# A change to a kernel

A Trainium2 kernel in raw Bass. Each change is traced through the code before it is run; then its result is given, and at the end why.

## The kernel

This version passes the check below. Parts that the changes do not touch are left out, as marked.

~~~python
import concourse.bass as bass
from concourse import mybir
from contextlib import ExitStack
class Tally:
    def __init__(self, sem):
        self.sem, self.n, self.at = sem, 0, None
    def enter(self, i, per):
        self.at = (i, per, self.n)
    def leave(self, trips):
        _, per, start = self.at
        self.n, self.at = start + per * trips, None
    def leave_iteration(self):
        assert self.n - self.at[2] == self.at[1], (self.n - self.at[2], self.at[1])
    def step(self, instruction):
        instruction.then_inc(self.sem, 1)
        self.n += 1
        return self.value()
    def value(self):
        return self.n if self.at is None else self.at[0] * self.at[1] + self.n
def gnn_stack_kernel(nc, A, out):
    f32, bf16, i32, u32, u8 = mybir.dt.float32, mybir.dt.bfloat16, mybir.dt.int32, mybir.dt.uint32, mybir.dt.uint8
    ALU, ACT, AX = mybir.AluOpType, mybir.ActivationFunctionType, mybir.AxisListType
    ds = bass.ds
    N, D = A["x"].shape
    E = A["src"].shape[0]
    P = 128
    TPG, GPC = 4, 8
    TPC = TPG * GPC
    NCH = -(-E // (P * TPC))
    T = NCH * TPC
# ... lines 31 to 33 left out
    NBK = -(-N // P)
    NV = NBK * P
    NG = NCH * GPC
    SPAN = TPG * P
    assert TPG == 4 and NG % 4 == 0
    QS = 4
    TS = 4
    RSLOTS = [24, 15, 15]
    FIRST_SLOT = [16, 0, 0]
    LAG = 12
# ... lines 44 to 49 stand in the diff
    EPS = 1e-5
    LASTROWS = N - (N // P) * P
    FULLB = N // P
    BATCH = [(0, 2), (2, 5)] + [(b, min(b + 5, NBK)) for b in range(5, NBK, 5)]
    NBT = len(BATCH)
    SLOT = {b: e + 1 + b - s for s, e in BATCH for b in range(s, e)}
    AT = {SLOT[b]: b for b in SLOT}
    STEPS = SLOT[NBK - 1] + 3
    NSLOT = 5
    assert NP % NCH == 0 and NCH * TPC * P - E < P and TPC * HEADS == P
    ctx = ExitStack()
    with ctx:
        ctx.enter_context(nc.allow_non_contiguous_dma(reason="columns of a few vectors, and one value for each window"))
        def sb(name, shape, dt=f32):
            return ctx.enter_context(nc.sbuf_tensor(name, shape, dt))
        def sem(name):
            return ctx.enter_context(nc.semaphore(name))
        def dram(name, shape, dt=f32):
            return nc.dram_tensor(name, shape, dt).ap()
        dpad = dram("dst_padded", (EP + 2,), i32)
        drow = dram("dst_in_window", (EP,), bf16)
        penrow_d = dram("open_tiles", (2, NCH, TPC), bf16)
        att0_d = dram("gat_rows", (NV, 132))
        rel_d = dram("relation_rows", (NV * NREL, D))
        gcn_d = dram("gcn_rows", (NV, D))
        kv_d = dram("key_value_rows", (NV, 2 * D))
# ... lines 76 to 79 left out
        numS = sb("sums_transposed", [P, N + SPAN])
        extS = sb("extra_sums_transposed", [8, N + SPAN])
# ... lines 82 to 91 left out
        srcI = sb("src_index", [P, T], i32)
        relI = sb("src_relation_index", [P, T], i32)
# ... lines 94 to 100 left out
        baseI = sb("window_base", [1, NCH * TPC], i32)
        span_baseI = sb("group_span_base", [1, NG], i32)
        tile_offI = sb("tile_offsets_in_span", [1, T], i32)
        nbI = sb("shared_node", [1, NCH], i32)
# ... lines 105 to 110 left out
        qwin = sb("query_window", [P, QS, TPG, 132])
# ... lines 112 to 137 left out
        Wr = sb("relation_weights", [P, NREL, D])
# ... lines 139 to 148 left out
        wecol = sb("edge_weight_columns", [P, 4])
        small = sb("gcn_small", [P, 16])
        pads_sb = Sb[0:1, 0].rearrange("p t j -> p (t j)")[:, 0:1 + P].bitcast(i32)
        iota_pi = sb("partition_int", [P, 1], i32)
        ones_f = sb("ones", [P, P])
        headmask = sb("head_mask", [P, HEADS])
        sel_deg = M2s[0:8, :]
# ... lines 156 to 161 stand in the diff
        assert at_part + NV <= RSLOTS[1] * TPG * 2 * D and RSLOTS[0] * TPG * 132 <= RSLOTS[1] * TPG * 2 * D
        lrows = ring[:, 0:at_dinv].rearrange("p (t w) -> p t w", w=D)
        dinvT = ring[:, at_dinv:at_stage]
        stage = ring[:, at_stage:at_part]
# ... lines 166 to 171 stand in the diff
                           for a, n in ((0, 6), (6, 2), (8, 8)))
        offsets_f = msg[0:1, 0].rearrange("p t d -> p (t d)")[:, 0:T]
        tmpA = msg[:, 1, :, :]
        tmpB = msg[:, 0, :, :]
        basisW = prod[:, 1, :].rearrange("p (b d) -> p b d", d=D)
        wqT = ST[:, 0, 0:2 * P].rearrange("p (q d) -> p q d", d=P)
        blkT = msg[:, 1, 0:2, :]
        iota_i = hrow[:, 0, :].bitcast(i32)
# ... lines 180 to 183 left out
        window_row = qwin[0:1].rearrange("p s t w -> p (s t w)")
        tile_f, span_f = (window_row[:, a:a + n] for a, n in ((0, T), (T, NG)))
# ... lines 186 to 192 left out
        NU = [ctx.enter_context(nc.psum_tensor(f"NU{i}", [P, 512], f32)) for i in range(2)]
# ... lines 194 to 197 left out
        names = """query_pads_stored tstored0 tstored1 tstored2 tstored3 tstored4 staged_odd part_ready ext_zeroed edge_ready
# ... lines 199 to 201 left out
            dve act_own pool_own
            k_used ex_used ex_ready rows_used
            drow_in0 drow_in1 st_ready expand_done prod_done qwe_kept
            alpha_ready xT_ready scans_ready rows_ready rowscan_ready cols_ready M_ready MT_ready am_ready
            delta_ready fac_psum ident_ready wprep_done we_ready r0_ready tab_kept rescaled gsum_done lin_used p_ready fac_ready msg_ready s_ready nu_ready nu_used factors_ready
            zeroed stats_ready sqrt_done norm_ready h_row hT_psum hT_block tab_psum staged stored0 stored1
# ... lines 208 to 217 stand in the diff
        SBASE = [0, 4 * NG, 5 * NG, NG, 2 * NG, 3 * NG]
        KV, QUERY = (4, 6), (5, 7)
        TABW = [133, NREL * D, D, D] + 2 * [2 * D, 132]
        GROUPS = [[5] * 5, [1] * NBK, [5, 5, 5, 5, 3, 2], [5, 5, 5, 5, 3, 2]] + 4 * [[2] * 12 + [1]]
        PARTS = [2, 1, 1, 1] + 4 * [1]
        STAGE_AT = [0, 0, 0, 0] + 2 * [0, NSLOT * 2 * 2 * D]
        STORE, TOTAL, OF_BLOCK = [], [], []
        count = [0] * NSLOT
        for n in range(8):
            slots = min(NSLOT, 4096 // (TABW[n] * GROUPS[n][0]))
            b0, groups, of = 0, [], {}
            for gi, m in enumerate(GROUPS[n]):
                slot = gi % slots
                of.update({b: gi for b in range(b0, b0 + m)})
                groups.append((slot, b0, m, count[slot]))
                count[slot] += 16 * PARTS[n]
# ... lines 234 to 237 left out
            TOTAL.append(list(count))
        STG = [0, NBK, 2 * NBK] + [3 * NBK] + [n * NBK + (NBK + 1) // 2 for n in range(3, 7)]
        CH = [(q, min(q + 512, NV)) for q in range(0, NV, 512)]
        NCHK = len(CH)
        def staged_rows(n, b):
            slot, b0, m, before = STORE[n][OF_BLOCK[n][b]]
            at = STAGE_AT[n] + (slot * GROUPS[n][0] + b - b0) * TABW[n]
            return stage[:, at:at + TABW[n]], slot, before
        block = ctx.enter_context(nc.Block())
        ATT = [dict(k=0, H=1, table=att0_d, width=132, win=q0_d, ww=4, v0=0),
# ... lines 248 to 253 stand in the diff
        def in_slot(s, ring_size):
            return s // ring_size + 1
        def landed(k, s):
            slot = s % RSLOTS[k]
            before = sum(-(-(NG - slot) // RSLOTS[j]) for j in range(k) if slot < RSLOTS[j])
            return 16 * TPG * (before + in_slot(s, RSLOTS[k]))
        def rows_of(a, s):
            rows = ring[:, 0:RSLOTS[a["k"]] * TPG * a["width"]].rearrange("p (t w) -> p t w", w=a["width"])
            at = TPG * ((s + FIRST_SLOT[a["k"]]) % RSLOTS[a["k"]])
            return rows[:, at:at + TPG, :]
# ... lines 264 to 268 left out
        def load_values(engine, at, name, n, top):
            held = [engine.alloc_register(f"{name}_{t}") for t in range(n)]
            engine.load(held, at)
            return [engine.snap(r, donate=True, min_val=0, max_val=top) for r in held]
        @block.sync
        def _(sp):
# ... lines 275 to 283 left out
            for name, to in (("src", src_in.bitcast(i32)), ("edge_type_8", type_in.bitcast(i32)), ("edge_weight", ew_in)):
# ... lines 285 to 288 left out
                sp.dma_start(to[rows:rows + 1, NCH - 1, 0:E - full - rows * P],
                             A[name][full + rows * P:E].unsqueeze(0)).then_inc(S["edges_loaded"], 16)
            sp.wait_ge(S["dst_copied"], 16)
            sp.wait_ge(S["pads_stored"], 32)
            for j in range(3):
                v = dpad[j:j + EP].rearrange("(c t p) -> t c p", t=TPC, p=P)
                for h in range(HEADS):
                    sp.dma_start(dst3[j].bitcast(i32)[TPC * h:TPC * h + TPC], v).then_inc(S["dst_loaded"], 16)
            bv = dpad[1:EP + 1].rearrange("(c t p) -> t c p", t=TPC, p=P)
            sp.dma_start(base_col.bitcast(i32), bv[:, :, 0]).then_inc(S["dst_loaded"], 16)
            sp.dma_start(baseI[:], dpad[1:EP + 1].rearrange("(g q) -> g q", q=P)[:, 0].unsqueeze(0)).then_inc(S["dst_loaded"], 16)
            sp.dma_start(nbI[:], dpad[0:EP].rearrange("(c q) -> c q", q=TPC * P)[:, 0].unsqueeze(0)).then_inc(S["dst_loaded"], 16)
            def store_tables(n, parts):
                for slot, b0, m, _ in STORE[n]:
# ... lines 303 to 307 left out
                    at = STAGE_AT[n] + slot * GROUPS[n][0] * TABW[n]
                    rows = stage[:, at:at + m * TABW[n]].rearrange("p (b w) -> p b w", w=TABW[n])
                    for table, width, off in parts:
                        sp.dma_start(table[b0 * P:(b0 + m) * P, :].rearrange("(b p) d -> p b d", p=P),
                                     rows[:, :, off:off + width]).then_inc(S[f"tstored{slot}"], 16)
            def tables_stored(n):
                for slot in range(NSLOT):
                    sp.wait_ge(S[f"tstored{slot}"], TOTAL[n][slot])
            def attention_inputs(a):
                b, k = att_base(a), a["k"]
                row = 4 * a["ww"]
                win = a["win"].rearrange("n w -> (n w)").bitcast(u8)
                sp.wait_ge(S["offsets_ready"], 1 if k == 0 else 2)
                sp.wait_ge(S["spans_ready"], 1)
                def row_inputs(s):
# ... lines 323 to 325 left out
                    sp.dma_start(drow_sb[:, half, :], drow[s * TPG * P:(s + 2) * TPG * P].unsqueeze(0).broadcast_to([P, 2 * TPG * P])
# ... lines 327 to 329 left out
                for s in range(NG):
                    if s % 2 == 0 and s + 4 < NG:
                        row_inputs(s + 4)
                    bases = load_values(sp, baseI[0:1, TPG * s:TPG * s + TPG], f"base_{k}_{s}", TPG, 4 * a["ww"] * N)
                    if s >= QS:
                        sp.wait_ge(S["expand_done"], b + s - QS + 1)
                    for t in range(TPG):
                        sp.dma_start(qwin[:, s % QS, t, 0:a["ww"]].bitcast(u8),
                                     win[ds(bases[t], P * row)].rearrange("(p w) -> p w", w=row)).then_inc(qwin_in[s % QS], 16)
# ... lines 339 to 343 left out
            sp.dma_start(penrow_d[1].rearrange("c t -> t c"), prefB[0:TPC, :, 0]).then_inc(S["pen_stored"], 16)
            sp.wait_ge(S["pen_stored"], 16)
            sp.wait_ge(S["stored1"], 16)
            for h in range(HEADS):
                sp.dma_start(penF_row[:, :, h, 1:TPC + 1], penrow_d[0:1]).then_inc(S["pen_loaded"], 16)
                sp.dma_start(penB_in[:, :, h, 0:TPC - 1], penrow_d[1:2, :, 0:TPC - 1]).then_inc(S["pen_loaded"], 16)
            sp.wait_ge(S["stored0"], 16)
# ... lines 351 to 359 stand in the diff
                tables_stored(QUERY[j])
                attention_inputs(ATT[1 + j])
            for b0, b1 in ((0, 6), (6, 12), (12, 18), (18, 22), (22, FULLB)):
                sp.wait_ge(S["xo_ready"], b1)
                sp.dma_start(out[b0 * P:b1 * P, :].rearrange("(b p) d -> p b d", p=P), xN[:, b0:b1, :]).then_inc(S["out_stored0"], 16)
            sp.wait_ge(S["xo_ready"], NBK)
            sp.dma_start(out[FULLB * P:N, :], xN[0:LASTROWS, FULLB, :]).then_inc(S["out_stored0"], 16)
            sp.wait_ge(S["out_stored0"], 16 * 6)
        @block.gpsimd
        def _(pool):
# ... lines 370 to 373 left out
            for to in (src_in.bitcast(i32), type_in.bitcast(i32), ew_in):
# ... lines 375 to 391 left out
            def attention_gathers(n, a):
                for slot in range(NSLOT):
                    pool.wait_ge(S[f"tstored{slot}"], TOTAL[n][slot])
                slots = RSLOTS[a["k"]]
                for s in range(NG):
                    if a["k"] == 0 and s == slots - FIRST_SLOT[0]:
                        pool.wait_ge(S["prep_done"], 1)
                    if a["k"] and s == at_stage // (TPG * a["width"]):
                        for slot in range(NSLOT):
                            pool.wait_ge(S[f"tstored{slot}"], TOTAL[n + 1][slot])
                    if s >= slots:
                        pool.wait_ge(S["msg_ready"], att_base(a) + s - slots + 1)
                    for t in range(TPG):
                        pool.indirect_dma_start(
                            out=rows_of(a, s)[:, t, :], out_offset=None, in_=a["table"],
                            in_offset=bass.IndirectOffsetOnAxis(ap=srcI[:, TPG * s + t:TPG * s + t + 1].bitcast(u32), axis=0)
                        ).then_inc(gathered[s % slots], 16)
            def linear_gathers(n, p):
# ... lines 410 to 423 stand in the diff
                    m = b1 - b0
                    part = edge_part[:, b0:b1, :]
                    own.step(pool.tensor_tensor(
                        part.rearrange("p b (h d) -> p b h d", h=HEADS),
                        WeB[j][:].rearrange("p (h d) -> p h d", h=HEADS).unsqueeze(1).broadcast_to([P, m, HEADS, HD]),
                        exN2[:, b0:b1, 0:4].unsqueeze(3).broadcast_to([P, m, HEADS, HD]), ALU.mult))
                    pool.wait_ge(own.sem, own.value())
                    last = pool.tensor_tensor(part, part, brow[:, 1 + j, :].unsqueeze(1).broadcast_to([P, m, D]), ALU.add)
                    if j == 1:
                        own.step(last)
                        pool.wait_ge(own.sem, own.value())
# ... lines 435 to 439 left out
            pool.memset(numS[:, 0:NV], 0.0).then_inc(S["zeroed"], 1)
            linear_gathers(1, LIN[0])
            pool.wait_ge(S["deg_psum"], 13)
            pool.memset(extS[:, 0:NV], 0.0).then_inc(S["ext_zeroed"], 1)
            linear_gathers(2, LIN[1])
            linear_gathers(3, LIN[2])
            pool.wait_ge(S["hT_all"], 2 * NCHK)
            pool.memset(numS[:, 0:NV], 0.0).then_inc(S["zeroed"], 1)
# ... lines 448 to 450 left out
            pool.memset(extS[:, 0:NV], 0.0).then_inc(S["ext_zeroed"], 1)
            pool.wait_ge(S["fin_psum"], 4 * NBK)
            pool.memset(numS[:, 0:NV], 0.0).then_inc(S["zeroed"], 1)
# ... lines 454 to 456 left out
        def _(act):
            own = Tally(S["act_own"])
            act.wait_ge(S["consts_ready"], 1)
            act.dma_start(dpad[0:1].unsqueeze(0), pads_sb[0:1, 0:1]).then_inc(S["pads_stored"], 16)
            act.dma_start(dpad[E + 1:EP + 2].unsqueeze(0), pads_sb[0:1, 1:EP + 2 - E]).then_inc(S["pads_stored"], 16)
# ... lines 462 to 465 left out
            load(acol[:, 0:1], A["L0_gnn_a_t"].unsqueeze(1))
            load(acol[:, 1:2], A["L0_gnn_a_s"].unsqueeze(1))
            load(g1nat, A["L2_gnn_W1"])
            load(g2nat, A["L2_gnn_W2"])
            for q in range(2):
                for m, x in enumerate("kvq"):
                    load(Rq[q][:, m * D:(m + 1) * D], A[f"L3_gnn_W{x}{q + 1}"])
                    load(bq[q][:, m * D:(m + 1) * D], A[f"L3_gnn_b{x}{q + 1}"].unsqueeze(0).broadcast_to([P, D]))
                load(Wsk[q][:], A[f"L3_gnn_Ws{q + 1}"])
                load(wecol[:, q:q + 1], A[f"L3_gnn_We{q + 1}"].rearrange("a d -> d a"))
                load(wecol[:, 2 + q:3 + q], A[f"L3_gnn_bq{q + 1}"].unsqueeze(1))
                load(brow[:, 1 + q, :], A[f"L3_gnn_bs{q + 1}"].unsqueeze(0).broadcast_to([P, D]))
                load(WeB[q][:], A[f"L3_gnn_We{q + 1}"].broadcast_to([P, D]))
            load(basisW, A["L1_gnn_weight"].rearrange("b i o -> i b o"))
            load(wcomp[:], A["L1_gnn_w_comp"].rearrange("r b -> (r b)").unsqueeze(0).broadcast_to([P, NREL * NBASE]))
            load(rootW[:], A["L1_gnn_root_weight"])
            load(brow[:, 0, :], A["L1_gnn_bias"].unsqueeze(0).broadcast_to([P, D]))
            for m, name in enumerate(("b1", "g1", "be1", "b2", "g2", "be2")):
                load(gcol[:, m:m + 1], A[f"L2_gnn_{name}"].unsqueeze(1))
            act.wait_ge(S["consts_ready"], 5)
            fill = pe8[:].rearrange("p k a t -> p (k a t)")
            act.dma_start(q0_d[NV:NP, :], fill[0:NP - NV, 0:4]).then_inc(S["query_pads_stored"], 16)
            act.dma_start(q_d[NV:NP, :], fill[0:NP - NV, 0:132]).then_inc(S["query_pads_stored"], 16)
# ... lines 489 to 515 left out
            def stage_table(b, n):
                to, slot, before = staged_rows(n, b)
                act.wait_ge(S["tab_psum"], NBK * n + b + 1)
                act.wait_ge(S[f"tstored{slot}"], before)
                if n == 0:
                    act.copy(to[:, 0:132], QXf[b % 2][:, 0:132]).then_inc(S["tab_kept"], 1)
                elif n == 1:
                    act.copy(to, QXf[b % 2][:, 0:NREL * D]).then_inc(S["staged"], 1)
# ... lines 524 to 536 left out
            def attention(a):
                k, b, cb, H = a["k"], att_base(a), a["k"] * NCH, a["H"]
                L3 = k > 0
                def targets(s):
                    half = s // 2 % 2
                    if s % 2 == 0:
                        act.wait_ge(S[f"drow_in{half}"], 16 * (k * (NG // 4) + s // 4 + 1))
                    q = s % 2 * TPG * P
                    own.step(act.activation(STa[:, s % 2, :], drow_sb[:, half, q:q + TPG * P], ACT.Square, bias=neg_iota_p[:]))
                    act.wait_ge(own.sem, own.value())
                    act.activation(onehot_of(k, s), STa[:, s % 2, :], ACT.Relu, bias=1.0, scale=-1.0
                                   ).then_inc(S["st_ready"], 1)
                def edge_terms(s):
                    act.wait_ge(S["expand_done"], b + s + 1)
                    if L3:
                        g = s % GPC
                        act.wait_ge(S["k_used"], (k - 1) * NG + s + 1)
                        act.copy(qwe[:, s // GPC % 2, :, TPG * g:TPG * (g + 1)].rearrange("p h t -> p t h"),
# ... lines 555 to 563 left out
                def edge_onehots(s):
# ... lines 565 to 573 left out
                    act.wait_ge(own.sem, own.value())
# ... lines 575 to 577 left out
                for s in range(NG + LAG - 2):
                    if s < NG:
                        edge_terms(s)
                    if s + TS < NG:
                        targets(s + TS)
                    c, r = divmod(s - GPC, GPC)
                    if r == 2 and 0 <= c < NCH:
                        exponentials(c)
                    if 0 <= s + 2 - LAG < NG:
                        edge_onehots(s + 2 - LAG)
            norm_tables(0, 0)
            attention(ATT[0])
            act.wait_ge(S["deg_ready"], 1)
            act.activation(dinvN[:, 0:NBK], exN[:, 0:NBK, 2], ACT.Sqrt, bias=1.0).then_inc(S["deg_sqrt"], 1)
            norm_tables(1, 1)
            for j in range(13):
# ... lines 594 to 600 stand in the diff
                               ).then_inc(S["gsum_ready"], 1)
                act.wait_ge(S["gsum_psum"], 2 * j + 2)
                act.activation(small[:, 4:5], MTB[:, 1:2], ACT.Sqrt, bias=eps_t[:], scale=1.0 / (N * D)).then_inc(S["gsqrt_done"], 1)
                act.wait_ge(S["gsq_ready"], 2 * j + 2)
            def graph_rows(q):
                w = slice(*CH[q])
                act.activation(hT[:, w], numT[:, w], ACT.Relu, bias=small[:, 7:8], scale=small[:, 6:7]).then_inc(S["hT_all"], 1)
            graph_norm(0)
            for q in range(2):
                graph_rows(q)
            for q in range(NCHK):
                for b in range(CH[q][0] // P, CH[q][1] // P):
                    if b % 2 == 0:
# ... lines 614 to 619 stand in the diff
            norm_tables(3, 4)
            attention(ATT[1])
            for b in range(NBK):
                turned(b, 4)
            attention(ATT[2])
        @block.vector
        def _(dve):
            d = Tally(S["dve"])
            def then(ins):
                dve.wait_ge(d.sem, d.step(ins))
# ... lines 630 to 634 left out
            dve.tensor_scalar(neg_iota_p[:], small[:, 15:16], -1.0, None, ALU.mult)
# ... lines 636 to 642 left out
            dve.tensor_copy(src_in, src_in.bitcast(i32)).then_inc(S["src_ready"], 1)
            dve.tensor_copy(type_in, type_in.bitcast(i32)).then_inc(S["src_ready"], 1)
            dve.wait_ge(S["weights_in1"], 16 * NWEIGHTS)
            for q in range(2):
                dve.tensor_scalar(hrow[:, q, :], ones_f[:], wecol[:, 2 + q:3 + q], None, ALU.mult)
                dve.tensor_scalar(WeH8[q][:, 4:8], headmask[:], wecol[:, q:q + 1], None, ALU.mult).then_inc(S["we_ready"], 1)
            for q in range(NBASE):
                for r in range(NREL):
                    co = wcomp[:, NBASE * r + q:NBASE * r + q + 1]
                    if q == 0:
                        last = dve.tensor_scalar(Wr[:, r, :], basisW[:, 0, :], co, None, ALU.mult)
                    else:
                        last = dve.scalar_tensor_tensor(Wr[:, r, :], basisW[:, q, :], co, Wr[:, r, :], ALU.mult, ALU.add)
                then(last)
            dve.wait_ge(S["lanesT_ready"], 3)
            then(dve.tensor_copy(srcI[:, 0:T], MID[:, 0:T]))
            dve.scalar_tensor_tensor(relI[:, 0:T], srcI[:, 0:T], float(NREL), MTB[:, 0:T], ALU.mult, ALU.add)
# ... lines 660 to 662 left out
            dve.tensor_scalar(R0[:, 131:132], R0[:, 130:131], 0.2, None, ALU.mult).then_inc(S["r0_ready"], 1)
# ... lines 664 to 671 left out
            def batch_factors(j, m):
# ... lines 673 to 675 left out
                dve.scalar_tensor_tensor(nbias[:, s:e], mv[:, s:e, 0], -1.0, rstd[:, s:e], ALU.mult, ALU.mult
# ... lines 677 to 685 left out
            def kept_rows(b):
                to, slot, before = staged_rows(0, b)
# ... lines 688 to 690 left out
            def stage_table(b, n):
                to, slot, before = staged_rows(n, b)
                dve.wait_ge(S["tab_psum"], NBK * n + b + 1)
                dve.wait_ge(S[f"tstored{slot}"], before)
                if n == 3:
                    dve.tensor_scalar(to, QXf[b % 2][:, 0:D], dinvN[:, b:b + 1], None, ALU.mult).then_inc(S["staged_odd"], 1)
                else:
                    j, at = (n - 4) // 2, (n - 4) % 2 * 2 * D
                    tt(to, QXf[(b + (n in QUERY)) % 2][:, 0:TABW[n]], bq[j][:, at:at + TABW[n]], ALU.add).then_inc(S["staged"], 1)
            def new_rows(b, f):
                xb = xN[:, b, :]
                dve.wait_ge(S["fin_psum"], NBK * f + b + 1)
                o = NU[b % 2][:, 0:P]
                if f == 0:
                    dve.scalar_tensor_tensor(tmpA[:, b % 2, :], wx[:, b, :], exN2[:, b, 1:2], o, ALU.mult, ALU.add
                                             ).then_inc(S["fin_used"], 1)
                    dve.wait_ge(S["fin_used"], b + 1)
                    then(dve.scalar_tensor_tensor(xb, tmpA[:, b % 2, :], exN2[:, b, 3:4], xb, ALU.mult, ALU.add))
# ... lines 709 to 734 left out
            def attention(a):
# ... lines 736 to 738 left out
                kb = (k - 1) * NG
                ex = 8 if L3 else 3
                for slot in range(NSLOT):
                    dve.wait_ge(S[f"tstored{slot}"], TOTAL[((0,) + QUERY)[k]][slot])
# ... lines 743 to 747 left out
                def products(s):
                    dve.wait_ge(S["expand_done"], b + s + 1)
                    dve.wait_ge(gathered[s % RSLOTS[k]], landed(k, s))
                    tt(prod[:, s % 2, :].rearrange("p (t w) -> p t w", w=D), QX[s % 2][:, :, 0:D],
                       rows_of(a, s)[:, :, 0:D], ALU.mult).then_inc(S["k_used"], 1)
                def head_sums(s):
                    g = s % GPC
                    dve.wait_ge(S["k_used"], kb + s + 1)
# ... lines 756 to 758 left out
                def add_sums(s):
                    if s % 4 == 0:
                        held["base"] = load_values(dve, span_baseI[0:1, s:s + 4], f"span_{k}_{s}", 4, N)
                    w = ds(held["base"][s % 4], SPAN)
                    dve.wait_ge(S["nu_ready"], b + s + 1)
                    if s % GPC == 0:
                        dve.wait_ge(S["rescaled"], cb + s // GPC + 1)
                    elif not L3 or s + LAG >= NG:
                        dve.wait_ge(S["ex_used"], b + s)
                    tt(numS[:, w], numS[:, w], NU[s % 2][:], ALU.add).then_inc(S["nu_used"], 1)
                    dve.wait_ge(S["ex_ready"], b + s + 1)
                    tt(extS[0:ex, w], extS[0:ex, w], MTB[0:ex, 0:SPAN], ALU.add).then_inc(S["ex_used"], 1)
                def messages(s):
                    g = s % GPC
                    v = rows_of(a, s)[:, :, a["v0"]:a["v0"] + D].rearrange("p t (h d) -> p t h d", h=H)
                    f = pe8[:, s // GPC % 2, 0:H, TPG * g:TPG * g + TPG].rearrange("p h t -> p t h").unsqueeze(3).broadcast_to([P, TPG, H, D // H])
                    if L3:
                        last = tt(msg[:, s % 2].rearrange("p t (h d) -> p t h d", h=H), v, f, ALU.mult)
                    else:
                        for t in range(TPG):
                            last = dve.tensor_scalar(msg[:, s % 2, t, :], v[:, t, 0, :],
                                                     pe8[:, s // GPC % 2, 0, TPG * g + t:TPG * g + t + 1], None, ALU.mult)
# ... lines 781 to 783 left out
                def scores(c):
                    if L3:
                        dve.wait_ge(S["qwe_kept"], kb + GPC * c + GPC)
                        then(tt(am[:], qwe[:, c % 2], ewP[:, c * TPC:(c + 1) * TPC].unsqueeze(1).broadcast_to([P, HEADS, TPC]), ALU.mult))
                        tt(alpha[:], am[:], alphax[:], ALU.add).then_inc(S["alpha_ready"], 1)
                    else:
                        dve.wait_ge(S["expand_done"], b + GPC * c + GPC)
                        for g in range(GPC):
                            dve.wait_ge(gathered[(GPC * c + g) % RSLOTS[k]], landed(k, GPC * c + g))
                        qx = self_scores(c)
                        at = (GPC * c + FIRST_SLOT[k]) % RSLOTS[k] * TPG
                        rows = ring[:, 0:RSLOTS[k] * TPG * 132].rearrange("p (t w) -> p t w", w=132)
                        then(tt(qwe[:, 0, 0, :], rows[:, at:at + TPC, D], qx[:, :, 0], ALU.add))
                        then(dve.scalar_tensor_tensor(alpha[:, 0, :], qwe[:, 0, 0, :], 0.2, qwe[:, 0, 0, :], ALU.mult, ALU.max))
# ... lines 798 to 821 left out
                def below_maxima(c):
# ... lines 823 to 830 left out
                    mnew = MID[0:1, 0:LN].rearrange("p (h t) -> p h t", h=HEADS)[:, 0:H, 0].unsqueeze(1).broadcast_to([1, 2, H])
                    then(tt(dl, rin[:, 0:H, 0].unsqueeze(1).broadcast_to([1, 2, H]), mnew, ALU.subtract))
                    dve.tensor_scalar(delta_feat[:].rearrange("p (h d) -> p h d", h=H),
                                      dl[:, 0, :].unsqueeze(2).broadcast_to([1, H, D // H]),
                                      cont_row[:, c:c + 1], None, ALU.mult)
                    dve.tensor_scalar((delta_ext3 if L3 else delta_ext0)[:, 0:2 * H].rearrange("p (a h) -> p a h", h=H), dl,
                                      cont_row[:, c:c + 1], None, ALU.mult).then_inc(S["delta_ready"], 1)
                    dve.tensor_copy(rin[:, 0:HEADS, 0:1], SF[:, 0:HEADS, TPC:TPC + 1])
                def factors(c):
                    dve.wait_ge(S["p_ready"], cb + c + 1)
                    if L3:
                        tt(pe8[:, c % 2, HEADS:2 * HEADS, :], pe8[:, c % 2, 0:HEADS, :],
                           ewP[:, c * TPC:(c + 1) * TPC].unsqueeze(1).broadcast_to([P, HEADS, TPC]), ALU.mult)
                    else:
                        tt(pe8[:, c % 2, 1, :], pe8[:, c % 2, 1, :], startP[:, c * TPC:(c + 1) * TPC], ALU.mult)
                def rescale(c):
                    shared, = load_values(dve, nbI[0:1, c:c + 1], f"shared_{k}_{c}", 1, N)
                    dve.wait_ge(S["fac_ready"], cb + c + 1)
                    if c:
                        dve.wait_ge(S["ex_used"], b + GPC * c)
                    w = ds(shared, 1)
                    dve.tensor_scalar(numT[:, w], numT[:, w], facs[:, 0:1], None, ALU.mult)
                    dve.tensor_scalar(extT[0:ex, w], extT[0:ex, w], facs[0:ex, 1:2], None, ALU.mult).then_inc(S["rescaled"], 1)
                FIRST = {0: scores, 1: row_scans, 2: below_maxima}
                SECOND = {0: tile_scans, 1: segment_maxima, 2: factors, LAG - GPC: rescale}
                for s in range(last_step):
                    c, r = divmod(s - GPC, GPC)
                    if L3 and 0 <= s - 1 < NG:
                        head_sums(s - 1)
                    if 0 <= s - 1 - LAG < NG:
                        add_sums(s - 1 - LAG)
                    if L3 and s < NG:
# ... lines 863 to 865 left out
                    if 0 <= s + 1 - LAG < NG:
# ... lines 867 to 869 left out
                dve.wait_ge(S["ex_used"], b + NG)
            def linear(p):
                for slot in range(NSLOT):
                    dve.wait_ge(S[f"tstored{slot}"], TOTAL[1 + p["k"]][slot])
# ... lines 874 to 876 left out
                def onehots(k):
                    K = NG * p["k"] + k
                    if k >= GPC:
                        dve.wait_ge(S["rows_used"], K - GPC + 1)
                    tt(Sl[:, k % GPC], iota_j[:].unsqueeze(1).broadcast_to([P, TPG, P]),
                       dstP[:, TPG * k:TPG * k + TPG].unsqueeze(2).broadcast_to([P, TPG, P]),
# ... lines 883 to 885 left out
                for k in range(NG):
                    K = NG * p["k"] + k
                    if k + AHEAD < NG:
                        onehots(k + AHEAD)
                    if p["k"] == 0 and k % GPC == 0:
                        c = k // GPC
# ... lines 892 to 894 left out
                    if k % 4 == 0:
                        held["base"] = load_values(dve, span_baseI[0:1, k:k + 4], f"lin_span_{K}", 4, N)
                    dve.wait_ge(S["rows_used"], K + 1)
                    if k:
                        dve.wait_ge(S["lin_used"], K)
                    w = ds(held["base"][k % 4], SPAN)
                    tt(numS[:, w], numS[:, w], NU[k % 2][:], ALU.add).then_inc(S["lin_used"], 1)
                dve.wait_ge(S["lin_used"], NG * (p["k"] + 1))
# ... lines 903 to 910 left out
            i3 = [x.bitcast(i32) for x in dst3]
            then(tt(dst_rel, i3[1][0:TPC], base_col.bitcast(i32).unsqueeze(2).broadcast_to([TPC, NCH, P]), ALU.subtract))
# ... lines 913 to 916 left out
            dve.tensor_scalar(cont_row[:], dst3[0][0:1, :, 0], -1.0, 1.0, ALU.mult, ALU.add).then_inc(S["lanes_ready"], 1)
            dve.tensor_scalar(fpen[:], dst3[0], -BIG, None, ALU.mult)
            then(dve.tensor_scalar(bpen[:, :, ::-1], dst3[2], -BIG, None, ALU.mult))
            for c in range(NCH):
                dve.tensor_tensor_scan(prefF[:, c, :], ones_f[:], fpen[:, c, :], 0.0, ALU.mult, ALU.add)
                last = dve.tensor_tensor_scan(prefB[:, c, ::-1], ones_f[:], bpen[:, c, :], 0.0, ALU.mult, ALU.add)
            last.then_inc(S["lanes_ready"], 1)
            then(dve.tensor_copy(tile_f, baseI[:]))
            dve.tensor_scalar(baseI[:], tile_f, 4.0 * ATT[0]["ww"], None, ALU.mult).then_inc(S["offsets_ready"], 1)
# ... lines 926 to 928 left out
            then(tt(tf, tf, span_f.unsqueeze(2).broadcast_to([1, NG, TPG]), ALU.subtract))
# ... lines 930 to 932 left out
            dve.tensor_copy(dstP[:], NU[0][:, 0:T])
            dve.tensor_copy(startP[:], NU[1][:, 0:T]).then_inc(S["idx_ready"], 1)
# ... lines 935 to 940 left out
            dve.memset(done_mark[:], 0.0).then_inc(S["numT_ready"], 1)
            extras()
            dve.tensor_copy(offsets_f, baseI[:]).then_inc(S["offsets_read"], 1)
            dve.wait_ge(S["offsets_read"], 1)
            dve.tensor_scalar(baseI[:], offsets_f, float(ATT[1]["ww"] // ATT[0]["ww"]), None, ALU.mult).then_inc(S["offsets_ready"], 1)
            dve.tensor_copy(sel_deg, ident[0:8, 2:3].broadcast_to([8, P])).then_inc(S["deg_ready"], 1)
            then(dve.tensor_scalar(exN2[:, 0:NBK, 0], exN[:, 0:NBK, 0], 0.0, None, ALU.is_equal))
            then(tt(exN2[:, 0:NBK, 1], exN[:, 0:NBK, 1], exN2[:, 0:NBK, 0], ALU.add))
            then(tt(exN2[:, 0:NBK, 2], exN[:, 0:NBK, 0], exN2[:, 0:NBK, 1], ALU.add))
# ... lines 950 to 957 stand in the diff
                for q in range(NCHK):
                    dve.wait_ge(S["gcn_pre_psum"], NCHK * j + q + 1)
                    w = slice(*CH[q])
                    tt(numS[:, w], QXf[q % 2][:, 0:CH[q][1] - CH[q][0]], dinvT[:, w], ALU.mult).then_inc(S["gcn_pre_used"], 1)
                linear(LIN[1 + j])
                tt(numS[:, N:NV], numS[:, N:NV], dinvT[:, N:NV], ALU.mult)
                dve.scalar_tensor_tensor(numT[:, 0:N], numT[:, 0:N], 1.0, dinvT[:, 0:N], ALU.mult, ALU.mult,
# ... lines 965 to 967 left out
                dve.scalar_tensor_tensor(small[:, 1:2], bc, float(N), small[:, 0:1], ALU.mult, ALU.add
                                         ).then_inc(S["gsum_done"], 1)
                dve.wait_ge(S["gsum_psum"], 2 * j + 1)
                dve.scalar_tensor_tensor(small[:, 2:3], MTB[:, 0:1], -1.0 / (N * D), bc, ALU.mult, ALU.add).then_inc(S["gsq_ready"], 1)
                dve.wait_ge(S["gsqrt_done"], j + 1)
                then(dve.reciprocal(small[:, 5:6], small[:, 4:5]))
                then(tt(small[:, 6:7], small[:, 5:6], gc, ALU.mult))
                dve.scalar_tensor_tensor(small[:, 7:8], small[:, 2:3], small[:, 6:7], bec, ALU.mult, ALU.add
# ... lines 976 to 985 left out
            def scaled_rows(b, j):
# ... lines 987 to 989 left out
                rden = exN2[:, b, 4:8].unsqueeze(2).broadcast_to([P, HEADS, HD])
                tt(tmpA[:, b % 4, :].rearrange("p (h d) -> p h d", h=HEADS),
                   NU[b % 2][:, 0:P].rearrange("p (h d) -> p h d", h=HEADS), rden, ALU.mult)
# ... lines 993 to 1001 left out
            for j in range(2):
                attention(ATT[1 + j])
                dve.memset(done_mark[:], 0.0).then_inc(S["numT_ready"], 1)
# ... lines 1005 to 1007 left out
                tt(exN2[:, 0:NBK, 0:4], exN[:, 0:NBK, 4:8], exN2[:, 0:NBK, 4:8], ALU.mult).then_inc(S["part_ready"], 1)
# ... lines 1009 to 1018 left out
        def _(pe):
            I = ident
            def mm(o, l, r, start=True, stop=True):
                return pe.matmul(o, l, r, start=start, stop=stop)
# ... lines 1023 to 1032 left out
            mm(QXf[1][:, 3 * D:3 * D + 1], W1nat, acol[:, 0:1])
            mm(QXf[1][:, 3 * D + 1:3 * D + 2], W2nat, acol[:, 1:2])
# ... lines 1035 to 1039 left out
            for q in range(2):
                mm(QXf[0][:, 512 + 4 * q:516 + 4 * q], wqT[:, q, :], WeH8[q][:, 4:8])
                last = mm(QXf[0][:, 520 + 4 * q:524 + 4 * q], hrow[:, q, :], WeH8[q][:, 4:8])
# ... lines 1043 to 1051 left out
            def table_block(b, m, n):
                k = (b + (n in QUERY)) % 2
                if n == 3:
                    pe.wait_ge(S["hT_all"], b * P // 512 + 1)
# ... lines 1056 to 1062 left out
                if n == 0:
                    last = mm(QXf[k][:, 0:132], h, R0[:])
                elif n == 1:
                    w = Wr[:].rearrange("p r d -> p (r d)")
                    mm(QXf[k][:, 0:512], h, w[:, 0:512])
                    last = mm(QXf[k][:, 512:1024], h, w[:, 512:1024])
                elif n in (2, 3):
                    last = mm(QXf[k][:, 0:D], h, (G1T, G2T)[n - 2][:])
                else:
                    j, at = (n - 4) // 2, (n - 4) % 2 * 2 * D
                    last = mm(QXf[k][:, 0:TABW[n]], h, Rq[j][:, at:at + TABW[n]])
                last.then_inc(S["tab_psum"], 1)
            def finish_block(b, f):
                if b == 0:
                    if f < 2 or f > 2:
                        pe.wait_ge(S["numT_ready"], (1, 2, None, 3, 4)[f])
                if f == 2:
                    pe.wait_ge(S["hT_all"], NCHK + b * P // 512 + 1)
# ... lines 1081 to 1083 left out
                o = NU[b % 2][:, 0:P]
                if f == 1:
                    mm(o, numT[:, w], I[:], stop=False)
                    last = mm(o, hT[:, w], rootW[:], start=False)
                else:
                    last = pe.transpose(o, hT[:, w] if f == 2 else numT[:, w], I[:])
                    if f > 2:
                        last = mm(QXf[b % 2][:, 512:512 + D], hT[:, w], Wsk[f - 3][:])
# ... lines 1092 to 1100 left out
            def offsets(s, name):
                return [0] + load_values(pe, tile_offI[0:1, TPG * s:TPG * s + TPG], f"{name}_{s}", TPG, SPAN - P)[1:]
            def clear(bank, rows):
                mm(bank[0:rows, 0:SPAN], zeros_w[:, 0:rows],
                   fpen[:, 0:TPG, :].rearrange("q c p -> q (c p)"), True, False)
            def attention(a):
# ... lines 1107 to 1109 left out
                kb = (k - 1) * NG
                sb0 = SBASE[k]
                def expand(s):
                    c, g = divmod(s, GPC)
                    pe.wait_ge(S["st_ready"], b + s + 1)
                    pe.wait_ge(qwin_in[s % QS], 16 * TPG * (k * (NG // QS) + in_slot(s, QS)))
                    if L3:
                        if s >= 2:
                            pe.wait_ge(S["qwe_kept"], kb + s - 1)
                    elif g == 0 and c >= 2:
                        pe.wait_ge(S["am_ready"], cb + c - 1)
                    for t in range(TPG):
                        to = QX[s % 2][:, t, 0:132] if L3 else QXf[c % 2][:, 4 * (TPG * g + t):4 * (TPG * g + t) + 4]
                        last = mm(to, onehot_of(k, s)[:, t * P:(t + 1) * P], qwin[:, s % QS, t, 0:a["ww"]])
# ... lines 1124 to 1128 left out
                def tile_ends(c):
                    pe.wait_ge(S["scans_ready"], cb + c + 1)
                    mm(MID[0:1, P:2 * P], Fs[:, P - 1:P], I[:])
                    mm(MID[0:1, 2 * P:3 * P], Bs[:, 0:1], I[:]).then_inc(S["rows_ready"], 1)
                def tile_starts(c):
                    pe.wait_ge(S["rowscan_ready"], cb + c + 1)
                    mm(MID[:, 384:385], before_row[:], ones_row[:, 0:1])
                    mm(MID[:, 385:386], after_row[:], ones_row[:, 0:1]).then_inc(S["cols_ready"], 1)
# ... lines 1137 to 1139 left out
                def spread_changes(c):
                    pe.wait_ge(S["delta_ready"], cb + c + 1)
                    mm(MID[:, 386:387], delta_feat[:], ones_row[:, 0:1])
                    mm(MID[0:ex, 387:388], (delta_ext3 if L3 else delta_ext0)[:, 0:ex], ones_row[:, 0:1]
                       ).then_inc(S["fac_psum"], 1)
                def node_sums(s):
                    c, g = divmod(s, GPC)
                    off = offsets(s, f"off_{k}")
                    pe.wait_ge(S["s_ready"], sb0 + s + 1)
                    pe.wait_ge(S["msg_ready"], b + s + 1)
                    clear(NU[s % 2], P)
                    for t in range(TPG):
                        last = mm(NU[s % 2][:, ds(off[t], P)], msg[:, s % 2, t, :], Sb[:, s % SBN, t, :], False, t == TPG - 1)
# ... lines 1153 to 1156 left out
                    for t in range(TPG):
                        last = mm(MTB[0:ex, ds(off[t], P)], pe8[:, c % 2, 0:ex, TPG * g + t], Sb[:, s % SBN, t, :], False, t == TPG - 1)
                    last.then_inc(S["ex_ready"], 1)
                HOPS = {0: (turn_scores, tile_ends), 1: (tile_starts, turn_maxima), 2: (spread_changes,)}
                for s in range(-1, last_step):
                    if 0 <= s + 1 < NG:
                        expand(s + 1)
                    if 0 <= s - LAG < NG:
                        node_sums(s - LAG)
                    c, r = divmod(s - GPC, GPC)
                    if r in HOPS and 0 <= c < NCH:
                        for hop in HOPS[r]:
                            hop(c)
            def linear(p):
                for k in range(NG):
                    K = NG * p["k"] + k
                    off = offsets(k, f"lin_off_{p['k']}")
                    if K >= 2:
# ... lines 1175 to 1183 stand in the diff
                pe.wait_ge(S["numT_ready"], (1, 3, 4)[j])
                for b in range(NBK):
                    last = pe.transpose(MID[:, 8 * b:8 * b + 8], extT[:, b * P:(b + 1) * P], I[0:8, 0:8])
                last.then_inc(S["ext_psum"], 1)
            def self_loops(j):
                for q in range(NCHK):
                    if q > 1:
# ... lines 1191 to 1195 left out
                    mm(QXf[q % 2][:, 0:CH[q][1] - CH[q][0]], (G1T, G2T)[j][:], hT[:, CH[q][0]:CH[q][1]]
                       ).then_inc(S["gcn_pre_psum"], 1)
            def graph_sums(j):
                pe.wait_ge(S["gsum_done"], j + 1)
                mm(MTB[:, 0:1], ones_f[:], small[:, 1:2]).then_inc(S["gsum_psum"], 1)
                pe.wait_ge(S["gsum_ready"], 2 * j + 2)
                mm(MTB[:, 1:2], ones_f[:], small[:, 3:4]).then_inc(S["gsum_psum"], 1)
            norm_tables(None, 0, 0)
            pe.wait_ge(S["lanes_ready"], 1)
            for x, to in ((dst_rel, NU[0][:]), (dst3[0][0:TPC], NU[1][:])):
# ... lines 1206 to 1213 left out
            for q in range(13):
                pe.wait_ge(S["deg_sqrt"], max(q, 1))
                mm(QXf[q % 2][:, 0:256], sel_deg, extT[:, 256 * q:256 * q + 256]).then_inc(S["deg_psum"], 1)
            linear(LIN[0])
            norm_tables(1, 2, 2)
            self_loops(0)
            linear(LIN[1])
# ... lines 1221 to 1224 left out
            linear(LIN[2])
# ... lines 1226 to 1259 left out
~~~

## The check

Each version is built for the chip and then run in the instruction-level simulator with its race detector on. The run must end, and the outputs must be finite and agree with the reference within bounds. A version can fail by a data race, a semaphore race, a deadlock, NaN or inf, wrong values, a read of memory that it has not written, or a refusal by the build. The simulator fills memory that was never written with NaN and refuses most reads of bytes that still belong to an earlier tile.

## Change 1, to the kernel above

~~~diff
--- before.py
+++ after.py
@@ -44,6 +44,7 @@
     SBN = 3
     LRING = 9
     AHEAD = 4
+    BY_SP, BY_ACT = (52, 102), (53, 103)
     HEADS, HD = 4, D // 4
     NREL, NBASE = A["L1_gnn_w_comp"].shape
     BIG = 1e30
@@ -156,6 +157,7 @@
         done_mark = sb("done_mark", [1, 1])
         sbrow = sb("tile_backward_row", [1, P])
         wcomp = sb("relation_coefficients", [P, NREL * NBASE])
+        row_at = sb("row_byte_offsets", [P, 4, TPG], i32)
         at_dinv = LRING * TPG * D
         at_stage = at_dinv + NP
         at_part = at_stage + 4096
@@ -166,6 +168,8 @@
         Sl = stage.rearrange("p (g t j) -> p g t j", t=TPG, j=P)
         edge_part = ring[:, at_part:at_part + NV].rearrange("p (b d) -> p b d", d=D)
         squares = ring[:, at_part:at_part + N]
+        flat_win = qwin[:].rearrange("p s t w -> p (s t w)")
+        own_rows = [flat_win[:, q * SPAN:(q + 1) * SPAN].rearrange("p (t d) -> p t d", d=D) for q in range(4)]
         W1nat, W2nat, g1nat, g2nat = (prod[:, 0, m * D:(m + 1) * D] for m in range(4))
         node_work = STa[:].rearrange("p k n -> p (k n)").bitcast(f32)
         stats, mv, exN2 = (node_work[:, NB * a:NB * (a + n)].rearrange("p (b n) -> p b n", n=n)
@@ -208,10 +212,13 @@
             gcn_pre_psum gcn_pre_used
             blk_copied fin_psum fin_used ext_psum  deg_psum deg_sqrt
             gsum_psum gsum_ready gsq_ready gsqrt_done gcn_done    out_stored0  xo_ready
-            numT_ready  hT_all deg_ready""".split()
+            numT_ready  hT_all deg_ready
+            row_at_ready""".split()
         S = {n: sem(n) for n in names}
         gathered = [sem(f"gathered{g}") for g in range(max(RSLOTS))]
         lgathered = [sem(f"linear_gathered{g}") for g in range(LRING)]
+        rows_in_sp = [sem(f"rows_in_sp{t}") for t in range(TPG)]
+        rows_in_act = [sem(f"rows_in_act{t}") for t in range(TPG)]
         qwin_in = [sem(f"qwin_in{g}") for g in range(QS)]
         NDL = 16 * (3 * HEADS + 3)
         NWEIGHTS = 6 + 2 * 11 + 4 + 6
@@ -248,6 +255,17 @@
                dict(k=1, H=HEADS, table=kv_d, width=2 * D, win=q_d, ww=132, v0=D),
                dict(k=2, H=HEADS, table=kv_d, width=2 * D, win=q_d, ww=132, v0=D)]
         LIN = [dict(k=0, table=rel_d, idx=relI), dict(k=1, table=gcn_d, idx=srcI), dict(k=2, table=gcn_d, idx=srcI)]
+        def by_rows(k):
+            return k in BY_SP or k in BY_ACT
+        FETCHED = [(p, k) for p in range(3) for k in range(NG) if not by_rows(k)]
+        FETCH_NO = {pk: q for q, pk in enumerate(FETCHED)}
+        def linear_rows(p, k):
+            if k in BY_SP:
+                return own_rows[BY_SP.index(k)]
+            if k in BY_ACT:
+                return own_rows[2 + BY_ACT.index(k)]
+            q = FETCH_NO[p, k] % LRING
+            return lrows[:, TPG * q:TPG * q + TPG, :]
         ORDER = ["att0", "lin0", "lin1", "lin2", "att1", "att2"]
         att_base = lambda a: a["k"] * NG
         last_step = NG + LAG + 2
@@ -351,9 +369,24 @@
             tables_stored(0)
             sp.wait_ge(S["query_pads_stored"], 32)
             attention_inputs(ATT[0])
+            def rows_one_by_one(n, p):
+                table = p["table"].rearrange("n d -> (n d)").bitcast(u8)
+                tables_stored(n)
+                sp.wait_ge(S["row_at_ready"], 1 + min(p["k"], 1))
+                for i, k in enumerate(BY_SP):
+                    if p["k"]:
+                        sp.wait_ge(S["rows_used"], NG * (p["k"] - 1) + k + 1)
+                    for e in range(P):
+                        at = load_values(sp, row_at[e:e + 1, i, :], f"sp_row_{p['k']}_{i}_{e}", TPG, 4 * D * ((NV if p["k"] else NV * NREL) - 1))
+                        for t in range(TPG):
+                            sp.dma_start(linear_rows(p["k"], k)[e:e + 1, t, :].bitcast(u8),
+                                         table[ds(at[t], 4 * D)].unsqueeze(0)).then_inc(rows_in_sp[t], 16)
             store_tables(1, [(rel_d.rearrange("(n r) d -> n (r d)", r=NREL), NREL * D, 0)])
+            rows_one_by_one(1, LIN[0])
             store_tables(2, [(gcn_d, D, 0)])
+            rows_one_by_one(2, LIN[1])
             store_tables(3, [(gcn_d, D, 0)])
+            rows_one_by_one(3, LIN[2])
             for j in range(2):
                 store_tables(KV[j], [(kv_d, 2 * D, 0)])
                 store_tables(QUERY[j], [(q_d, 132, 0)])
@@ -410,14 +443,17 @@
                 for slot in range(NSLOT):
                     pool.wait_ge(S[f"tstored{slot}"], TOTAL[n][slot])
                 for k in range(NG):
-                    K = NG * p["k"] + k
-                    if k >= LRING:
-                        pool.wait_ge(S["rows_used"], K - LRING + 1)
+                    if by_rows(k):
+                        continue
+                    q = FETCH_NO[p["k"], k]
+                    if q >= LRING:
+                        before, kb = FETCHED[q - LRING]
+                        pool.wait_ge(S["rows_used"], NG * before + kb + 1)
                     for t in range(TPG):
                         pool.indirect_dma_start(
-                            out=lrows[:, TPG * (K % LRING) + t, :], out_offset=None, in_=p["table"],
+                            out=linear_rows(p["k"], k)[:, t, :], out_offset=None, in_=p["table"],
                             in_offset=bass.IndirectOffsetOnAxis(ap=p["idx"][:, TPG * k + t:TPG * k + t + 1].bitcast(u32), axis=0)
-                        ).then_inc(lgathered[K % LRING], 16)
+                        ).then_inc(lgathered[q % LRING], 16)
             def edge_parts(j):
                 pool.wait_ge(S["part_ready"], j + 1)
                 for b0, b1 in ((0, 1), (1, 3), (3, 6), (6, 10), (10, 15), (15, 20), (20, NBK)):
@@ -594,7 +630,22 @@
                 act.wait_ge(S["deg_psum"], j + 1)
                 act.activation(dinvT[:, j * 256:(j + 1) * 256], QXf[j % 2][:, 0:256], ACT.Sqrt, bias=1.0
                                ).then_inc(S["deg_sqrt"], 1)
+            def rows_one_by_one(n, p):
+                table = p["table"].rearrange("n d -> (n d)").bitcast(u8)
+                for slot in range(NSLOT):
+                    act.wait_ge(S[f"tstored{slot}"], TOTAL[n][slot])
+                act.wait_ge(S["row_at_ready"], 1 + min(p["k"], 1))
+                for i, k in enumerate(BY_ACT):
+                    if p["k"]:
+                        act.wait_ge(S["rows_used"], NG * (p["k"] - 1) + k + 1)
+                    for e in range(P):
+                        at = load_values(act, row_at[e:e + 1, 2 + i, :], f"act_row_{p['k']}_{i}_{e}", TPG, 4 * D * ((NV if p["k"] else NV * NREL) - 1))
+                        for t in range(TPG):
+                            act.dma_start(linear_rows(p["k"], k)[e:e + 1, t, :].bitcast(u8),
+                                          table[ds(at[t], 4 * D)].unsqueeze(0)).then_inc(rows_in_act[t], 16)
+            rows_one_by_one(1, LIN[0])
             norm_tables(2, 2)
+            rows_one_by_one(2, LIN[1])
             def graph_norm(j):
                 act.wait_ge(S["gsq_ready"], 2 * j + 1)
                 act.activation(squares, numT[:, 0:N], ACT.Square, bias=small[:, 2:3], accum_out=small[:, 3:4]
@@ -614,6 +665,7 @@
                         stage_table(b, 3)
                 if q + 2 < NCHK:
                     graph_rows(q + 2)
+            rows_one_by_one(3, LIN[2])
             graph_norm(1)
             for q in range(NCHK):
                 graph_rows(q)
@@ -950,8 +1002,14 @@
             then(dve.reciprocal(exN2[:, 0:NBK, 3], exN2[:, 0:NBK, 2]))
             dve.wait_ge(S["deg_sqrt"], 1)
             then(dve.reciprocal(dinvN[:, 0:NBK], dinvN[:, 0:NBK]))
+            def row_offsets(idx):
+                for i, k in enumerate(BY_SP + BY_ACT):
+                    last = dve.tensor_scalar(row_at[:, i, :], idx[:, TPG * k:TPG * k + TPG], 4.0 * D, None, ALU.mult)
+                last.then_inc(S["row_at_ready"], 1)
+            row_offsets(relI)
             norm_tables(0, 1, 1)
             linear(LIN[0])
+            row_offsets(srcI)
             dve.memset(done_mark[:], 0.0).then_inc(S["numT_ready"], 1)
             norm_tables(1, 2, 2)
             def graph_layer(j):
@@ -1175,9 +1233,15 @@
                         pe.wait_ge(S["lin_used"], K - 1)
                     clear(NU[k % 2], P)
                     pe.wait_ge(S["s_ready"], SBASE[3 + p["k"]] + k + 1)
-                    pe.wait_ge(lgathered[K % LRING], 16 * TPG * (K // LRING + 1))
+                    if not by_rows(k):
+                        q = FETCH_NO[p["k"], k]
+                        pe.wait_ge(lgathered[q % LRING], 16 * TPG * (q // LRING + 1))
                     for t in range(TPG):
-                        last = mm(NU[k % 2][:, ds(off[t], P)], lrows[:, TPG * (K % LRING) + t, :], Sl[:, k % GPC, t, :],
+                        if k in BY_SP:
+                            pe.wait_ge(rows_in_sp[t], 16 * P * (2 * p["k"] + BY_SP.index(k) + 1))
+                        if k in BY_ACT:
+                            pe.wait_ge(rows_in_act[t], 16 * P * (2 * p["k"] + BY_ACT.index(k) + 1))
+                        last = mm(NU[k % 2][:, ds(off[t], P)], linear_rows(p["k"], k)[:, t, :], Sl[:, k % GPC, t, :],
                                   False, t == TPG - 1)
                     last.then_inc(S["rows_used"], 1)
             def transposes_of_extras(j):
~~~

### Trace

**1. The diff, hunk by hunk.**
- Constants: `BY_SP = (52, 102)`, `BY_ACT = (53, 103)`.
- New SBUF tile `row_at` [128, 4, 4] int32, 64 bytes a partition.
- `own_rows`: four [P, 4, 128] views laid over `qwin`.
- Semaphores: `row_at_ready`, `rows_in_sp[0..3]`, `rows_in_act[0..3]`.
- Helpers: `by_rows`, `FETCHED`, `FETCH_NO`, `linear_rows`.
- SP: `rows_one_by_one` after each of `store_tables(1)`, `(2)` and `(3)`.
- Pool: `linear_gathers` skips the four groups and renumbers the ring by `q`.
- ACT: the same row routine in three places.
- DVE: `row_offsets(relI)` before `linear(LIN[0])`, `row_offsets(srcI)` after it.
- PE: `linear` waits per `t` for the new groups and reads `linear_rows`.

**2. Group numbers and space.** Do 102 and 103 exist? The thirteen 256-column pieces of `dinvT` suggest a padded length of 3328, and `NP % NCH == 0` and `NG = NCH * GPC` fit NCH = 13 and NG = 104. The lines defining NP are left out. With NG = 104, groups 102 and 103 are the last two. `qwin` holds 4·4·132 = 2112 floats a partition and `own_rows` needs 4·512 = 2048, so the views fit.

**3. Do the first row DMAs overwrite `qwin` while attention 0 reads it?** SP and ACT both wait `row_at_ready >= 1`. DVE raises that in `row_offsets(relI)`, after `attention(ATT[0])`, which ends on `dve.wait_ge(S["ex_used"], b + NG)`. Every product or score step there followed `expand_done`, which follows the matmuls reading `qwin`. The window DMAs had landed before those matmuls through `qwin_in`. This overlap is ordered.

**4. Does attention 1 overwrite `own_rows` while pass 2 reads them?** For s < QS the window DMAs have no `expand_done` wait. SP reaches them after `store_tables(KV[0])` and `tables_stored(QUERY[0])`, whose rows come from `hT`. That `hT` follows graph norm 1, which reads sums produced after `dve.wait_ge(S["rows_used"], K + 1)` for all of pass 2. PE's reads are therefore complete.

**5. Offsets.** `row_at` is idx times 512. With NREL = 8, as `Wr[:, 0:512]` and `[512:1024]` show, the largest offset is about 25,600·512 = 13.1 million, a multiple of 512 below 2^24, so fp32 arithmetic is exact. DVE multiplying into int32 SBUF is an ordinary operand choice. The producer is `last.then_inc(S["row_at_ready"], 1)`; since `last` is the fourth instruction of one in-order engine, the preceding three writes to separate columns are announced with it. VectorE is strict FIFO, and the operands all start at partition 0. The second `row_offsets(srcI)` follows `linear(LIN[0])`, so the loads that fed the pass-0 DMAs have been consumed before the overwrite.

**6. Pool's renumbered ring.** q = 0..8 use slots 0..8 without a wait. At q = 9, `FETCHED[0]` = (0, 0), so Pool waits `rows_used >= 1`. For k = 54, q = 52: slot 7, earlier q = 43 is k = 43, wait 44. At the start of pass 1, q = 100: slot 1, earlier q = 91. Group 52 was skipped, then 53, so q = 91 is k = 93 and the wait is 94. PE waits 64·(q // 9 + 1) on `lgathered[q % 9]`: q = 100 gives 64·12 = 768, and slot 1 has had q = 1, 10, ..., 91, which is eleven groups, then this one. The counts agree, and a slot is never refilled before its reader has counted.

**7. Cycles.** SP's pass-0 rows need table 1 stored, which SP did just before, and `row_at_ready`, which DVE raises before `linear(LIN[0])`. ACT reaches its rows after the thirteen `deg_sqrt` steps, which PE feeds before `linear(LIN[0])`. For pass 1 ACT waits for the stores of table 2, and SP does those after issuing its pass-0 rows without needing ACT's rows. For pass 2 the same holds after the staging loop for table 3. No cycle appears in the printed lines.

**8. The row semaphores.** SP runs i = 0 (k = 52): e = 0..127, t = 0..3, each DMA `.then_inc(rows_in_sp[t], 16)`. So `rows_in_sp[0]` receives 128·16 = 2048 from group 52. SP goes straight on to i = 1 (k = 102) on the same semaphore, for another 2048. PE's wait for group 52 in pass 0 is `16 * P * (2*0 + 0 + 1)` = 2048, and for group 102 it is 4096.

Is there anything between the last issue for group 52 and the first for group 102? In pass 0 `if p["k"]:` is false, so SP waits for nothing between them. PE's reading of group 52 is not required either, because the two groups use separate buffers, `own_rows[0]` and `own_rows[1]`.

Could queue order stand in for a wait? The Trainium skill's DMA page says completion is not FIFO per issuing engine: a DMA raises its semaphore per SDMA engine, and two DMAs in flight sharing one semaphore can meet a wait before the earlier one has fully landed. With HWDGE the sequencer even posts 16 − k at once. So 2048 may be made from 127 complete rows of group 52 plus increments from row 0 of group 102. PE may then multiply a row of `own_rows[0]` that has not landed.

**9. Later passes.** In pass 1, i = 1 waits `rows_used >= NG*0 + 102 + 1` = 103. Table 2 exists only after all of pass 0, so `rows_used` is already 104 and that wait holds nothing back. The pass-1 wait for 52 is 2048·3 = 6144, while increments of 102 carry the count on to 8192. Pass 2 repeats it with 10240 and 12288. ACT has the same fault with 53 and 103 on `rows_in_act[t]`. Across passes the semaphore is safe: PE waited for the full 4096 before pass 1 could begin.

**10. The split by `t`.** Does it help? It separates the four tiles of one group, not the two groups. All 128 DMAs of one tile counted to one total would be sound if nothing else could add; the second group can. By contrast the gather ring gives each in-flight slot its own semaphore and refills only after `rows_used`.

**11. Weighing.** Overlaps, counts, offsets and ring arithmetic close. The fault left is one wait, 2048 on `rows_in_sp[t]`, that increments of group 102 can help to meet while those of group 52 are pending. It is present on every schedule in all three passes, on both engines. The unordered read of `own_rows[0]` is its consequence, so a semaphore race is the report expected first. The remaining doubt is whether the checker treats DMAs of one queue as completing in order. The forecast is failure by semaphore race.

Verdict before the run: it fails with a semaphore race (chance of passing: 17 in 100).

### Result

The version failed with a semaphore race.

~~~text
SemaphoreRace: SP (I-1541) increments semaphore 235:rows_in_sp0 from 2048 to 2064 and is not ordered after PE (I-40442)'s wait for it >= 2048, which can be met by SP (I-901) (incremented it to 16), SP (I-906) (incremented it to 32), SP (I-911) (incremented it to 48), SP (I-916) (incremented it to 64), SP (I-921) (incremented it to 80), SP (I-926) (incremented it to 96), SP (I-931) (incremented it to 112), SP (I-936) (incremented it to 128), SP (I-941) (incremented it to 144), SP (I-946) (incremented it to 160), SP (I-951) (incremented it to 176), SP (I-956) (incremented it to 192), SP (I-961) (incremented it to 208), SP (I-966) (incremented it to 224), SP (I-971) (incremented it to 240), SP (I-976) (incremented it to 256), SP (I-981) (incremented it to 272), SP (I-986) (incremented it to 288), SP (I-991) (incremented it to 304), SP (I-996) (incremented it to 320), SP (I-1001) (incremente
~~~

## Trying a fix

Step 8 found this: `rows_in_sp0` is `rows_in_sp[0]`, 2048 is PE's total for group 52, and SP's increment to 2064 is row 0 of group 102. The ACT pair needs the same cure: each group its own semaphores, here one for every two tiles.

~~~diff
--- before.py
+++ after.py
@@ -381,5 +381,5 @@
                         for t in range(TPG):
                             sp.dma_start(linear_rows(p["k"], k)[e:e + 1, t, :].bitcast(u8),
-                                         table[ds(at[t], 4 * D)].unsqueeze(0)).then_inc(rows_in_sp[t], 16)
+                                         table[ds(at[t], 4 * D)].unsqueeze(0)).then_inc(rows_in_sp[2 * i + t // 2], 16)
             store_tables(1, [(rel_d.rearrange("(n r) d -> n (r d)", r=NREL), NREL * D, 0)])
             rows_one_by_one(1, LIN[0])
@@ -643,5 +643,5 @@
                         for t in range(TPG):
                             act.dma_start(linear_rows(p["k"], k)[e:e + 1, t, :].bitcast(u8),
-                                          table[ds(at[t], 4 * D)].unsqueeze(0)).then_inc(rows_in_act[t], 16)
+                                          table[ds(at[t], 4 * D)].unsqueeze(0)).then_inc(rows_in_act[2 * i + t // 2], 16)
             rows_one_by_one(1, LIN[0])
             norm_tables(2, 2)
@@ -1239,7 +1239,7 @@
                     for t in range(TPG):
                         if k in BY_SP:
-                            pe.wait_ge(rows_in_sp[t], 16 * P * (2 * p["k"] + BY_SP.index(k) + 1))
+                            pe.wait_ge(rows_in_sp[2 * BY_SP.index(k) + t // 2], 16 * P * 2 * (p["k"] + 1))
                         if k in BY_ACT:
-                            pe.wait_ge(rows_in_act[t], 16 * P * (2 * p["k"] + BY_ACT.index(k) + 1))
+                            pe.wait_ge(rows_in_act[2 * BY_ACT.index(k) + t // 2], 16 * P * 2 * (p["k"] + 1))
                         last = mm(NU[k % 2][:, ds(off[t], P)], linear_rows(p["k"], k)[:, t, :], Sl[:, k % GPC, t, :],
                                   False, t == TPG - 1)
~~~

Each semaphore now serves one group and two tiles: 2·128·16 = 4096 a pass. PE waits for 4096, 8192 and 12288, and the next pass's increments follow `rows_used` for the same group. No semaphore is added, and the greatest count stays 12288. A miscount would deadlock, but the four index expressions agree. The main remaining risk is a second fault in left-out lines, such as the `qwin` overlap, that the early stop hid. Chance of passing: 83 in 100.

The patched version passed the check.

The pass bears out giving each group its own count, 4096 a pass on each semaphore; the patched version was not run on a chip. The patch cures the fault on both engines, though no run tested the ACT hunks alone. It gives up the separate wait for each tile: the matmul of tile 0 now also waits for tile 1's rows, and that of tile 2 for tile 3's. The printed code shows no third place to mend. A miscount would deadlock only where a wait asks for more than is added; a wait for less than the total would race.

## Why change 1 failed

The rule is in the Trainium skill's DMA page: completion is not FIFO per issuing engine, so an in-flight buffer needs its own semaphore where another buffer's increments can stand in for its own at the wait. Before the change, group 52 had a ring slot with its own `lgathered` semaphore, and the wait on `rows_used` before a refill kept later increments behind PE's wait.

A chip would be exposed too: PE could multiply a row of `own_rows[0]` that has not landed. The skill page reports stale partitions on trn2 from the same sharing. This kernel was not run on a chip.

The trace in hindsight. The forecast was right, and step 8 decided it.

The numbers recount: wait 44 for k = 54, wait 94 and 768 at q = 100, and 6144, 8192, 10240 and 12288 in the later passes.

Step 2 inferred NG = 104: its formula, `NG = NCH * GPC`, is printed, but the value of E is not, and the lines defining NP are left out. Step 4 rests partly on left-out store and graph-norm lines. The doubt in step 11, whether the checker takes one queue's DMAs as completing in order, is answered as far as this run goes: issue order on SP did not excuse the increment.

The twin fault of step 9 on `rows_in_act[t]` was not reported by the message. The patched version removes it with the same split by group. Its pass also agrees with steps 3 to 7 in the simulator.

To carry over. When a change streams two buffers through one DMA semaphore, check whether the second buffer's increments can arrive before the wait for the first is met. Unless the second buffer's increments are ordered after that wait, or after the increments that it counts, a running total does not show which buffer has landed. In passes 1 and 2 a wait stands between the two issues, and it orders neither.
